# A change to a kernel

A Trainium2 kernel in Tile. Each change is traced through the code before it is run; then its result is given, and at the end why.

## The inputs

The reference program's inputs, by name, type and shape:

~~~text
x: float32 [128, 128, 256]
adj: float32 [128, 128, 128]
L0_gnn_w_se: float32 [3, 256]
L0_gnn_b_se: float32 [3]
L0_gnn_conv1_w: float32 [256, 256, 1]
L0_gnn_bn1_g: float32 [256]
L0_gnn_bn1_b: float32 [256]
L0_gnn_bn1_m: float32 [256]
L0_gnn_bn1_v: float32 [256]
L0_gnn_conv2_w: float32 [256, 256, 17]
L0_gnn_bn2_g: float32 [256]
L0_gnn_bn2_b: float32 [256]
L0_gnn_bn2_m: float32 [256]
L0_gnn_bn2_v: float32 [256]
L0_gnn_w_msg: float32 [256, 256]
L0_gnn_b_msg: float32 [256]
L0_gnn_w_ih: float32 [768, 512]
L0_gnn_b_ih: float32 [768]
L0_gnn_w_hh: float32 [768, 256]
L0_gnn_b_hh: float32 [768]
L1_gnn_W1: float32 [5, 256, 512]
L1_gnn_b1: float32 [5, 512]
L1_gnn_W2: float32 [5, 512, 256]
L1_gnn_b2: float32 [5, 256]
L1_gnn_fusion_w: float32 [5]
~~~

## The kernel

This version passes the check below. Parts that the changes do not touch are left out, as marked.

~~~python
from contextlib import ExitStack
import numpy as np
import concourse.bass as bass
import concourse.tile as tile
from concourse import mybir
from concourse._compat import with_exitstack
FP = mybir.dt.float32
AF = mybir.ActivationFunctionType
ALU = mybir.AluOpType
PSUM = bass.MemoryType.PSUM
DRAM = bass.MemoryType.DRAM
B, N, D = 128, 128, 256
TAPS, PAD = 17, 8
HID = 512
EPS = 1e-5
P = 128
GB = 4
NQ = B // GB
F = 48
OB = F - TAPS + 1
NB = N // OB
BG = P // NB
BQ = BG // GB
NBAT = B // BG
NF = F // 2 - 1
NSLOT = 72
HB = NB // 2 * F
SB = 16
QS = SB // GB
NBLK = B // SB
GROUPS = [list(range(25)), list(range(9)), [0, 9, 10, 11, 12, 13, 14],
          [6, 7, 8, 12, 13, 14], [3, 4, 5, 9, 10, 11]]
NG = len(GROUPS)
SIZES = [len(g) for g in GROUPS]
OFFS = [sum(SIZES[:i]) for i in range(NG)]
NR = sum(SIZES)
NN = 25
RP = 64
WIDE = 32
def _runs():
    out = []
    for g, nodes in enumerate(GROUPS):
        i = 0
        while i < len(nodes):
            j = i
            while j + 1 < len(nodes) and nodes[j + 1] == nodes[j] + 1:
                j += 1
            out.append((OFFS[g] + i, nodes[i], j - i + 1))
            i = j + 1
    return out
# ... lines 51 to 53 left out
    tap = np.zeros((TAPS, NSLOT))
# ... lines 55 to 82 left out
    fwd, inv, tap = _fourier()
# ... lines 84 to 103 left out
        for role, factors in roles.items():
# ... lines 105 to 120 left out
    at, o = {}, 0
    for name, a in parts.items():
        at[name] = (o, o + a.shape[1])
        o += a.shape[1]
    return np.concatenate(list(parts.values()), 1).astype(np.float32), at
CONSTS, CAT = _constants()
VECS = [("bn1_g", 2), ("bn1_b", 2), ("bn1_m", 2), ("bn1_v", 2), ("bn2_g", 2), ("bn2_b", 2),
# ... lines 128 to 132 left out
NVEC = _o
class Lane:
    def __init__(self, programs, ahead=1, weight=1.0):
        self.waiting, self.ahead, self.weight = list(programs), ahead, weight
        self.running = []
        self.done = 0.0
    def fill(self, now):
        while self.waiting and len(self.running) < self.ahead:
            self.running.append([self.waiting.pop(0), now])
        return bool(self.running)
    def first(self):
        return min(self.running, key=lambda r: r[1])
class Order:
    def __init__(self):
        self.now = 0.0
    def run(self, *lanes, until=None):
        for lane in lanes:
            lane.done = 0.0
        while True:
            live = [lane for lane in lanes if lane.fill(self.now)]
            if not live or (until is not None and until not in live):
                return
            live.sort(key=lambda lane: lane.done / lane.weight)
            picks = [(lane, lane.first()) for lane in live]
            lane, r = next((p for p in picks if p[1][1] <= self.now),
                           min(picks, key=lambda p: p[1][1]))
            self.now = max(self.now, r[1])
            step = next(r[0], None)
            if step is None:
                lane.running.remove(r)
                continue
            self.now += step[0]
            lane.done += step[0]
            r[1] = self.now + step[1]
@with_exitstack
def kernel_body(ctx: ExitStack, tc: tile.TileContext, x, adj, consts, vecs, w_se, conv1_w,
# ... lines 169 to 171 left out
    dr = ctx.enter_context(tc.tile_pool(name="dr", bufs=1, space=DRAM))
    cp = ctx.enter_context(tc.tile_pool(name="cp", bufs=1))
    wp = ctx.enter_context(tc.tile_pool(name="wp", bufs=1))
    f2 = ctx.enter_context(tc.tile_pool(name="f2", bufs=2))
    pacc = ctx.enter_context(tc.tile_pool(name="pacc", bufs=4, space=PSUM))
    ptmp = ctx.enter_context(tc.tile_pool(name="ptmp", bufs=4, space=PSUM))
    hTd = [dr.tile([P, 2, 512], FP, name=f"hTd{q}") for q in range(NQ)]
    wfd = dr.tile([NSLOT, D, D], FP, name="wfd")
    yd = [dr.tile([P, F, D], FP, name=f"yd{b}") for b in range(NBAT)]
    x1d = [dr.tile([SB, WIDE, D], FP, name=f"x1d{b}") for b in range(NBLK)]
    cst = cp.tile([P, CONSTS.shape[1]], FP, name="cst")
    nc.scalar.dma_start(out=cst, in_=consts)
    vec = cp.tile([P, NVEC], FP, name="vec")
    nc.scalar.dma_start(out=vec, in_=vecs)
    def c(name):
        a, b = CAT[name]
        return cst[:, a:b]
    def v(name, i=None):
        a, b = VAT[name]
        return vec[:, a:b] if i is None else vec[:, a + i:a + i + 1]
    ident = c("ident")
    fwd, inv = c("fwd"), c("inv")
    def weight(pool, src, shape, pattern, name, eng, **kw):
        t = pool.tile(shape, FP, name=name)
        eng.dma_start(out=t, in_=src.rearrange(pattern, p=P, **kw))
        return t
    c1w = weight(wp, conv1_w, [P, 2, D], "(k p) o -> p k o", "c1w", nc.scalar)
    wse = weight(wp, w_se, [P, 2, 67], "(k p) o -> p k o", "wse", nc.scalar)
    wmsg = weight(wp, w_msg, [P, 2, D], "(k p) o -> p k o", "wmsg", nc.scalar)
    bmsg = cp.tile([P, D], FP, name="bmsg")
    nc.scalar.dma_start(out=bmsg, in_=b_msg.partition_broadcast(P))
    scl, sft = {}, {}
    for bn in ("bn1", "bn2"):
        s = cp.tile([P, 2], FP, name=f"s_{bn}")
        nc.vector.tensor_scalar(s, v(bn + "_v"), EPS, None, op0=ALU.add)
        nc.gpsimd.tensor_tensor(s, s, c("mhalf")[:, :2], ALU.pow)
        nc.vector.tensor_mul(s, s, v(bn + "_g"))
        t = cp.tile([P, 2], FP, name=f"t_{bn}")
        nc.vector.tensor_mul(t, v(bn + "_m"), s)
        nc.vector.tensor_sub(t, v(bn + "_b"), t)
        scl[bn], sft[bn] = s, t
    brz = cp.tile([P, 4], FP, name="brz")
    nc.vector.tensor_add(brz, v("b_ih")[:, 0:4], v("b_hh")[:, 0:4])
    prow = ptmp.tile([P, 4, P], FP, tag="tmp", name="prow")
    for i, a in enumerate((scl["bn1"][:, 0:1], scl["bn1"][:, 1:2], sft["bn1"][:, 0:1],
                           sft["bn1"][:, 1:2])):
        wide = f2.tile([P, P], FP, tag="wide", name=f"wide{i}")
        nc.vector.tensor_copy(wide, a.to_broadcast([P, P]))
        nc.tensor.matmul(prow[:, i], wide, ident, start=True, stop=True)
    brow = cp.tile([P, D], FP, name="brow")
    nc.vector.tensor_copy(brow, prow[:, 2:4].rearrange("p a c -> p (a c)"))
    for k in range(2):
        nc.vector.tensor_mul(c1w[:, k], c1w[:, k], prow[:, 0:2].rearrange("p a c -> p (a c)"))
    wse9 = wp.tile([P, 2, WIDE], FP, name="wse9")
    nc.vector.memset(wse9, 0.0)
    for role in range(3):
        nc.vector.tensor_copy(wse9[:, :, 3 * role:3 * role + 3], wse[:, :, :3])
    pbs = ptmp.tile([P, 512], FP, tag="tmp", name="pbs")
    nc.tensor.matmul(pbs[:, :1], c("sel"), v("b_se"), start=True, stop=True)
    bse = cp.tile([P, 1], FP, name="bse")
    nc.vector.tensor_copy(bse, pbs[:, :1])
    emb = c("emb")
    embb = cp.tile([P, 4], FP, name="embb")
    nc.vector.scalar_tensor_tensor(embb, emb[:, 4:8], bse, emb[:, 8:12],
                                   op0=ALU.mult, op1=ALU.add)
    def layernorm(dst, src, tag):
        st = f2.tile([P, 4, 6], FP, tag=tag + "st", name="st")
        mv = f2.tile([P, 4, 2], FP, tag=tag + "mv", name="mv")
        rs = f2.tile([P, 4], FP, tag=tag + "rs", name="rs")
        for t in range(4):
            nc.vector.bn_stats(st[:, t], src[:, t])
            nc.vector.bn_aggr(mv[:, t], st[:, t])
        nc.vector.tensor_scalar(rs, mv[:, :, 1], EPS, None, op0=ALU.add)
        nc.gpsimd.tensor_tensor(rs, rs, c("mhalf")[:, :4], ALU.pow)
        for t in range(4):
            nc.vector.tensor_scalar(dst[:, t], src[:, t], mv[:, t, 0:1], rs[:, t:t + 1],
                                    op0=ALU.subtract, op1=ALU.mult)
    lab = ExitStack()
    ab = lab.enter_context(tc.tile_pool(name="ab", bufs=2, side="right"))
    xf = lab.enter_context(tc.tile_pool(name="xf", bufs=1, side="right"))
    X = xf.tile([P, 2, F, P], FP, name="X")
    XA, LOADED, A_DONE, B_DONE, G_DONE, C_DONE = {}, set(), set(), set(), {-1}, set()
    def load_x(t, q):
        for j in range(GB):
            nc.sync.dma_start(out=t[j * WIDE:(j + 1) * WIDE],
                              in_=x[q * GB + j].rearrange("(t n) c -> n t c", n=WIDE))
    def load_xa(q):
        LOADED.add(q)
        XA[q] = ab.tile([P, 4, D], FP, tag="xa", name=f"xa{q}", bufs=3)
        load_x(XA[q], q)
    def stage_a(q):
        while q // BQ and q // BQ - 1 not in B_DONE:
            yield 0.0, 1.0
        for n in (q, q + 1):
            if n not in LOADED and n < NQ and n // BQ == q // BQ:
                load_xa(n)
        yield 0.0, 3.0 if q % BQ == 0 else 0.0
        xn = XA.pop(q)
        layernorm(xn, xn, "a")
        yield 0.0, 8.0
        hT = ab.tile([P, 2, 512], FP, tag="hTa", name=f"hTa{q}")
        for cc in range(2):
            ph = ptmp.tile([P, 4, GB, WIDE], FP, tag="tmp", name=f"ph{q}_{cc}")
            for t in range(4):
                nc.tensor.transpose(ph[:, t].rearrange("p j n -> p (j n)"),
                                    xn[:, t, cc * P:(cc + 1) * P], ident)
            nc.scalar.activation(
                hT[:, cc].rearrange("p (j t n) -> p t j n", j=GB, t=4), ph, AF.Relu)
        yield 0.9, 2.5
        nc.gpsimd.dma_start(out=hTd[q], in_=hT)
        h1 = ab.tile([P, GB, D], FP, tag="h1", name=f"h1{q}")
        for h in range(2):
            pc = ptmp.tile([P, 2, D], FP, tag="tmp", name=f"pc{q}_{h}")
            for i in range(2):
                for k in range(2):
                    nc.tensor.matmul(pc[:, i], hT[:, k, (2 * h + i) * N:(2 * h + i + 1) * N],
                                     c1w[:, k], start=(k == 0), stop=(k == 1))
            s = slice(2 * h, 2 * h + 2)
            nc.vector.tensor_tensor(h1[:, s], pc, brow[:, None, :].to_broadcast([P, 2, D]),
                                    ALU.add)
            nc.gpsimd.tensor_scalar(h1[:, s], h1[:, s], 0.0, None, op0=ALU.max)
            yield 1.75, 2.5 * h
        for h in range(2):
            for k in range(2):
                pf = ptmp.tile([P, 2, D], FP, tag="tmp", name=f"pf{q}_{k}_{h}")
                for i in range(2):
                    nc.tensor.matmul(pf[:, i, :F * NB], h1[:, 2 * h + i, k * P:(k + 1) * P],
                                     fwd, start=True, stop=True)
                g0 = (q % BQ * GB + 2 * h) * NB
                dst = X[:, k, :, g0:g0 + 2 * NB].rearrange("p f (g b) -> p f g b", b=NB)
                src = pf[:, :, :F * NB].rearrange("p g (f b) -> p f g b", b=NB)
                if k == 0:
                    nc.vector.tensor_copy(dst, src)
                else:
                    nc.scalar.activation(dst, src, AF.Copy)
            yield 1.3, 0.0
        A_DONE.add(q)
    def load_taps(tw):
        wts = []
        for n in range(4):
            wt = tw.tile([P, 16, D], FP, tag="wt", name=f"wt{n}", bufs=4)
            src = conv2_w.rearrange("(r n i) t o -> n t r i o", r=4, n=4)[n]
            for r in range(4):
                nc.sync.dma_start(out=wt[32 * r:32 * r + 16], in_=src[:16, r])
            nc.sync.dma_start(out=wt[16::32], in_=src[16])
            wts.append(wt)
        return wts
    def tap_weights(tw, wts):
        for n in range(4):
            for m in range(8):
                st = tw.tile([NSLOT, 4, 512], FP, tag="ws", name=f"ws{n}_{m}")
                for r in range(4):
                    pw = pacc.tile([P, 512], FP, tag="acc", name=f"pw{n}_{m}_{r}")
                    rows = slice(32 * r, 32 * r + TAPS)
                    nc.tensor.matmul(
                        pw[:NSLOT], c("tap")[rows],
                        wts[n][rows, 2 * m:2 * m + 2].rearrange("t i o -> t (i o)"),
                        start=True, stop=True)
                    if r == 3:
                        nc.vector.tensor_copy(st[:, r], pw[:NSLOT])
                    else:
                        nc.scalar.activation(st[:, r], pw[:NSLOT], AF.Copy)
                i0 = 16 * n + 2 * m
                nc.gpsimd.dma_start(
                    out=wfd.rearrange("s (r i) o -> s r i o", r=4)[:, :, i0:i0 + 2],
                    in_=st.rearrange("s r (i o) -> s r i o", i=2))
                yield 0.9, 1.2
    def stage_b(bat):
        while not all(q in A_DONE for q in range(bat * BQ, (bat + 1) * BQ)):
            yield 0.0, 0.5
        WF = {}
        def load_w(f):
            w = WF[f] = xf.tile([P, 2, 3, D], FP, tag="wf", name=f"wf{bat}_{f}", bufs=3)
            a, n = (0, 2) if f == 0 else (3 * f - 1, 3)
            for k in range(2):
                nc.sync.dma_start(out=w[:, k, :n],
                                  in_=wfd[a:a + n, k * P:(k + 1) * P].rearrange("s p o -> p s o"))
        XS = {}
        def add_x(f):
            XS[f] = xf.tile([P, 2, P], FP, tag="xs", name=f"xs{bat}_{f}", bufs=3)
            nc.gpsimd.tensor_tensor(XS[f], X[:, :, 2 * f], X[:, :, 2 * f + 1], ALU.add)
        for f in range(2):
            load_w(f)
        add_x(1)
        yield 0.0, 2.0
        late = None
        for f in range(NF + 1):
            if f + 2 <= NF:
                load_w(f + 2)
                add_x(f + 2)
            w = WF.pop(f)
            y = xf.tile([P, 2, D], FP, tag="y", name=f"y{bat}_{f}", bufs=3)
            if f == 0:
                pa = pacc.tile([P, 2, D], FP, tag="acc", name=f"pa{bat}_{f}")
                for s in range(2):
                    for k in range(2):
                        nc.tensor.matmul(pa[:, s], X[:, k, s], w[:, k, s],
                                         start=(k == 0), stop=(k == 1))
                nc.vector.tensor_copy(y, pa)
            else:
                pa = pacc.tile([P, D], FP, tag="acc", name=f"pa{bat}_{f}")
                pb = pacc.tile([P, 2, D], FP, tag="acc", name=f"pb{bat}_{f}")
                xs = XS.pop(f)
                for k in range(2):
                    nc.tensor.matmul(pa, xs[:, k], w[:, k, 0], start=(k == 0), stop=(k == 1))
                for s, part in ((0, 1), (1, 0)):
                    for k in range(2):
                        nc.tensor.matmul(pb[:, s], X[:, k, 2 * f + part], w[:, k, 1 + s],
                                         start=(k == 0), stop=(k == 1))
                pac = f2.tile([P, D], FP, tag="pac", name=f"pac{bat}_{f}")
                nc.scalar.activation(pac, pa, AF.Copy)
                nc.vector.tensor_tensor(y, pac[:, None, :].to_broadcast([P, 2, D]), pb, ALU.add)
            if late is not None:
                nc.gpsimd.dma_start(out=yd[bat][:, 2 * f - 2:2 * f], in_=late)
            late = y
            yield 1.7 if f == 0 else 2.6, 1.0
        nc.gpsimd.dma_start(out=yd[bat][:, F - 2:F], in_=late)
        B_DONE.add(bat)
    IN, X1 = {}, {}
    def load_c(q):
        hT = io.tile([P, 2, 512], FP, tag="hT", name=f"hT{q}")
        nc.sync.dma_start(out=hT, in_=hTd[q])
        ad = io.tile([P, GB, N], FP, tag="adj", name=f"adj{q}")
        nc.sync.dma_start(out=ad, in_=adj[q * GB:(q + 1) * GB].rearrange("b n m -> n b m"))
        IN[q] = [hT, ad]
    def load_c2(q):
        yt = io.tile([HB, 2 * GB, D], FP, tag="yt", name=f"yt{q}")
        x0 = q % BQ * 2 * GB
        nc.sync.dma_start(
            out=yt, in_=yd[q // BQ].rearrange("(x b) f c -> (b f) x c", b=NB // 2)
            [:, x0:x0 + 2 * GB])
        xt = io.tile([P, 4, D], FP, tag="xt", name=f"xt{q}")
        load_x(xt, q)
        IN[q] += [yt, xt]
    def stage_c(q):
        while q - 1 not in G_DONE:
            yield 0.0, 0.5
        if q == 0:
            load_c(0)
            yield 0.0, 4.0
        hT, ad = IN[q][:2]
        if q + 1 < NQ:
            load_c(q + 1)
        pse = ptmp.tile([P, 512], FP, tag="tmp", name=f"pse{q}")
# ... lines 416 to 419 left out
        ef = fr.tile([P, 4, N], FP, tag="r", name=f"ef{q}")
# ... lines 421 to 427 left out
        lr = fr.tile([P, 2, N], FP, tag="lr", name=f"lr{q}")
        nc.gpsimd.tensor_tensor(lr, ef[:, 0::2], ef[:, 1::2], ALU.mult)
        yield 0.5, 0.0
        msgs = []
        for h in range(2):
            pm = ptmp.tile([P, 2, D], FP, tag="tmp", name=f"pm{q}_{h}")
# ... lines 434 to 438 left out
            msg = fr.tile([P, 2, D], FP, tag=f"msg{h}", name=f"msg{q}_{h}")
# ... lines 440 to 443 left out
        pds = [(ptmp, pacc)[i % 2].tile([P, N], FP, tag=("tmp", "acc")[i % 2], name=f"pd{q}_{i}")
               for i in range(GB)]
        pt = ptmp.tile([P, GB, N], FP, tag="tmp", name=f"pt{q}")
        aT = fr.tile([P, GB, N], FP, tag="z", name=f"aT{q}")
# ... lines 448 to 456 left out
        xm = fr.tile([P, 2, 512], FP, tag="xnmp", name=f"xnmp{q}")
        for h in range(2):
            px = ptmp.tile([P, 2, 2, N], FP, tag="tmp", name=f"px{q}_{h}")
# ... lines 460 to 466 left out
        while q // BQ not in B_DONE:
# ... lines 468 to 471 left out
        yt, xt = IN.pop(q)[2:]
        xc = fr.tile([P, 2, 512], FP, tag="xc", name=f"xc{q}")
        for co in range(2):
            pc = pacc.tile([P, 512], FP, tag="acc", name=f"pi{q}_{co}")
# ... lines 476 to 478 left out
            nc.vector.scalar_tensor_tensor(xc[:, co], pc, scl["bn2"][:, co:co + 1], hT[:, co],
                                           op0=ALU.mult, op1=ALU.add)
# ... lines 481 to 485 left out
        go = fr.tile([P, 2, 512], FP, tag="go", name=f"go{q}")
        def gate(ps, col, ih, hh):
            ops = []
            if hh:
                ops += [(whh[:, k, col:col + P], hT[:, k]) for k in range(2)]
            if ih:
                ops += [(wih[:, i, col:col + P], a) for i, a in xin]
            for i, (w, a) in enumerate(ops):
                nc.tensor.matmul(ps, w, a, start=(i == 0), stop=(i == len(ops) - 1))
        for dc in range(2):
            pr = pacc.tile([P, 512], FP, tag="acc", name=f"pr{q}_{dc}")
            gate(pr, dc * P, True, True)
            r = fr.tile([P, 512], FP, tag="r", name=f"r{q}_{dc}")
            nc.scalar.activation(r, pr, AF.Sigmoid, bias=brz[:, dc:dc + 1])
            yield 5.2, 0.0
            ph = pacc.tile([P, 512], FP, tag="acc", name=f"pg{q}_{dc}")
            gate(ph, 2 * D + dc * P, False, True)
            nc.vector.scalar_tensor_tensor(r, ph, v("b_hh", 4 + dc), r, op0=ALU.add, op1=ALU.mult)
            yield 1.75, 0.0
            pn = pacc.tile([P, 512], FP, tag="acc", name=f"pn{q}_{dc}")
# ... lines 506 to 509 left out
            pz = pacc.tile([P, 512], FP, tag="acc", name=f"pz{q}_{dc}")
            gate(pz, D + dc * P, True, True)
            z = fr.tile([P, 512], FP, tag="z", name=f"z{q}_{dc}")
            nc.scalar.activation(z, pz, AF.Sigmoid, bias=brz[:, 2 + dc:3 + dc])
            d = fr.tile([P, 512], FP, tag="d", name=f"d{q}_{dc}")
# ... lines 515 to 523 left out
        for h in range(2):
            po = ptmp.tile([P, 2, D], FP, tag="tmp", name=f"po{q}_{h}")
# ... lines 526 to 544 left out
    S, B1_DONE, P_DONE, Y_DONE = {}, set(), set(), set()
    def setup_1():
        while NBAT - 1 not in B_DONE:
            yield 0.0, 1.0
        lab.close()
        pool = S["pool"] = ctx.enter_context(
            tc.tile_pool(name="l1", bufs=1, side="right", reuse_waits="tile"))
        S["pool2"] = ctx.enter_context(
            tc.tile_pool(name="l2", bufs=2, side="right", reuse_waits="tile"))
        b2s = pool.tile([NG, D], FP, name="b2s")
        nc.sync.dma_start(out=b2s, in_=b2)
        fus = pool.tile([P, NG], FP, name="fus")
        nc.sync.dma_start(out=fus, in_=fusion_w.partition_broadcast(P))
        S["w1"] = weight(pool, W1, [P, 5, 2, HID], "g (k p) o -> p g k o", "w1", nc.sync)
        S["w2"] = weight(pool, W2, [P, 5, 4, D], "g (k p) o -> p g k o", "w2", nc.sync)
        at2 = S["at2"] = [pool.tile([P, SB // 2, 2, RP], FP, name=f"at2{i}") for i in range(2)]
        r4 = S["r4"] = [pool.tile([P, QS, GB, NR], FP, name=f"r4{i}") for i in range(2)]
        S["yz"] = pool.tile([P, 2, SB, RP], FP, name="yz")
        S["b1"] = pool.tile([NN, SB, RP], FP, name="b1")
        for t in (*at2, *r4, S["yz"], S["b1"]):
            nc.gpsimd.memset(t, 0.0)
        yield 0.0, 12.0
        fmx = pool.tile([P, 1], FP, name="fmx")
        nc.vector.reduce_max(fmx, fus, axis=mybir.AxisListType.X)
        nc.vector.tensor_scalar(fus, fus, fmx, None, op0=ALU.subtract)
        nc.scalar.activation(fus, fus, AF.Exp)
        fsm = pool.tile([P, 1], FP, name="fsm")
        nc.vector.reduce_sum(fsm, fus, axis=mybir.AxisListType.X)
        nc.vector.reciprocal(fsm, fsm)
        nc.vector.tensor_scalar(fus, fus, fsm, None, op0=ALU.mult)
        nc.vector.tensor_mul(fus, fus, c("grp"))
        wrow = pool.tile([P, 1], FP, name="wrow")
        nc.vector.reduce_sum(wrow, fus, axis=mybir.AxisListType.X)
        s2w = S["s2w"] = pool.tile([P, 2 * WIDE], FP, name="s2w")
        nc.vector.tensor_scalar(s2w, c("s2"), wrow, None, op0=ALU.mult)
        b2row = S["b2row"] = pool.tile([P, D], FP, name="b2row")
        pb2 = ptmp.tile([P, 512], FP, tag="tmp", name="pb2")
        nc.tensor.matmul(pb2[:, :D], c("grpt")[:NG], b2s, start=True, stop=True)
        nc.vector.tensor_copy(b2row, pb2[:, :D])
        last = NBLK - 1
        X1[last] = S["pool2"].tile([P, QS, D], FP, tag="x1l", name=f"x1_{last}", bufs=1)
        P_DONE.add(-1)
        B1_DONE.add(-1)
        Y_DONE.add(-1)
        yield 0.5, 0.0
    def rows_of_x(blk, wait=True):
        ready = all(q in C_DONE for q in range(blk * QS, (blk + 1) * QS))
        if blk in S or not (wait or ready and blk - 1 in Y_DONE):
            return
        while not (all(q in C_DONE for q in range(blk * QS, (blk + 1) * QS))
                   and blk - 1 in Y_DONE):
            yield 0.0, 0.5
        if blk not in X1:
# ... lines 598 to 600 left out
        x1h = S[blk] = pool2.tile([P, QS, D], FP, tag="x1h", name=f"x1h{blk}", bufs=1)
        layernorm(x1h, X1[blk], "b")
        nc.gpsimd.tensor_scalar(x1h, x1h, 0.0, None, op0=ALU.max)
        yield 0.0, 8.0 if wait else 0.0
    def load_x1(blk):
        X1[blk] = S["pool2"].tile([P, QS, D], FP, tag="x1", name=f"x1_{blk}")
        for j in range(GB):
            nc.sync.dma_start(out=X1[blk][j * WIDE:(j + 1) * WIDE],
                              in_=x1d[blk].rearrange("(q j) n c -> j n q c", j=GB)[j])
    def prepare(blk):
# ... lines 611 to 614 left out
        aj = pool2.tile([NN, SB, NN], FP, tag="aj", name=f"aj{blk}")
        nc.sync.dma_start(out=aj, in_=adj[blk * SB:(blk + 1) * SB, :NN, :NN]
                          .rearrange("b n m -> n b m"))
        if blk not in X1 and all(q in C_DONE for q in range(blk * QS, (blk + 1) * QS)):
# ... lines 619 to 624 left out
        dg = pool2.tile([NN, SB, NG], FP, tag="dg", name=f"dg{blk}")
# ... lines 626 to 629 left out
        pa = ptmp.tile([P, SB // 2, RP], FP, tag="tmp", name=f"pa{blk}")
# ... lines 631 to 633 left out
        ac = pool.tile([P, SB // 2, RP], FP, tag="ac", name=f"ac{blk}")
        nc.vector.tensor_mul(ac, pa, c("same")[:, None, :].to_broadcast([P, SB // 2, RP]))
        pdg = ptmp.tile([P, SB // 2, 2, NG], FP, tag="tmp", name=f"pdg{blk}")
        nc.tensor.matmul(pdg.rearrange("p a s g -> p (a s g)"), c("et")[:NN],
                         dg.rearrange("n b g -> n (b g)"), start=True, stop=True)
        dsel = pool.tile([P, SB // 2, 2 * NG], FP, tag="dsel", name=f"dsel{blk}")
        nc.vector.tensor_mul(dsel, pdg.rearrange("p a s g -> p a (s g)"),
                             c("sgrp")[:, None, :].to_broadcast([P, SB // 2, 2 * NG]))
        dm = pool.tile([P, SB // 2], FP, tag="dm", name=f"dm{blk}")
        zo = pool.tile([P, SB // 2], FP, tag="zo", name=f"zo{blk}")
# ... lines 644 to 646 left out
        nc.gpsimd.tensor_tensor(dm, dm, c("mhalf"), ALU.pow)
        nc.gpsimd.tensor_mul(zo, zo, dm)
        nc.gpsimd.tensor_sub(dm, dm, zo)
        yield 2.0, 3.0
        yield from rows_of_x(blk, wait=False)
        dd = pool.tile([P, SB // 2, RP], FP, tag="dd", name=f"dd{blk}")
        nc.vector.tensor_mul(dd, c("diag")[:, None, :].to_broadcast([P, SB // 2, RP]),
# ... lines 654 to 656 left out
        pg = ptmp.tile([P, SB // 2, RP], FP, tag="tmp", name=f"pg{blk}")
# ... lines 658 to 662 left out
        pr4 = ptmp.tile([P, QS, 2, RP], FP, tag="tmp", name=f"pr4{blk}")
# ... lines 664 to 671 left out
    def block(blk):
        while not (blk in P_DONE and blk - 1 in B1_DONE):
# ... lines 674 to 677 left out
        for q in range(QS):
            py = ptmp.tile([P, 2, GB, NR], FP, tag="tmp", name=f"py{blk}_{q}")
# ... lines 680 to 686 left out
        hs = {}
        def first(g):
            n, o = SIZES[g], OFFS[g]
            hh = hs[g] = pool.tile([P, 4, SB, n], FP, tag="hh", name=f"hh{blk}_{g}", bufs=2)
            for m in range(4):
                ph = pacc.tile([P, SB, n], FP, tag="acc", name=f"ph1{blk}_{g}_{m}")
                for k in range(2):
                    nc.tensor.matmul(ph, w1[:, g, k, m * P:(m + 1) * P],
                                     yz[:, k, :, o:o + n], start=(k == 0), stop=(k == 1))
                nc.scalar.activation(hh[:, m], ph, AF.Relu, bias=v("b1", g * 4 + m))
        def second(g):
            n, o = SIZES[g], OFFS[g]
            for cc in range(2):
                pz = pacc.tile([P, SB, n], FP, tag="acc", name=f"pz1{blk}_{g}_{cc}")
                for m in range(4):
                    nc.tensor.matmul(pz, w2[:, g, m, cc * P:(cc + 1) * P], hs[g][:, m],
                                     start=(m == 0), stop=(m == 3))
                nc.vector.tensor_copy(yz[:, cc, :, o:o + n], pz)
# ... lines 705 to 711 left out
        zts = {}
        def turn(q):
            pz = ptmp.tile([P, 2, D], FP, tag="tmp", name=f"pzt{blk}_{q}")
            for a in range(2):
                for cc in range(2):
                    b0 = q * GB + 2 * a
                    nc.tensor.transpose(
                        pz[:, a, cc * P:(cc + 1) * P],
                        yz[:, cc, b0:b0 + 2, :].rearrange("p s r -> p (s r)"), ident)
            zt = zts[q] = pool.tile([P, 2, D], FP, tag="zt", name=f"zt{blk}_{q}", bufs=4)
            nc.scalar.activation(zt, pz, AF.Copy)
        def gather(q):
            zt = zts[q]
            pg2 = ptmp.tile([P, 2, D], FP, tag="tmp", name=f"pg2{blk}_{q}")
            for a in range(2):
                nc.tensor.matmul(pg2[:, a], at2[:, 2 * q + a].rearrange("p s r -> p (s r)"),
                                 zt[:, a], start=True, stop=True)
            nc.vector.tensor_tensor(zt, pg2, b2row[:, None, :].to_broadcast([P, 2, D]), ALU.add)
            nc.scalar.activation(zt, zt, AF.Relu)
        def fuse(q):
            zt = zts.pop(q)
            pf = ptmp.tile([P, D], FP, tag="tmp", name=f"pfu{blk}_{q}")
            for a in range(2):
                nc.tensor.matmul(pf[a * 2 * WIDE:(a + 1) * 2 * WIDE], s2w, zt[:, a],
                                 start=True, stop=True)
            nc.vector.tensor_add(x1[:, q], x1[:, q], pf)
        for q in range(QS):
            turn(q)
            yield 0.45, 0.2
        for q in range(QS):
            gather(q)
            yield 0.9, 0.2
        B1_DONE.add(blk)
        for q in range(QS):
            fuse(q)
            yield 0.5, 0.0 if q < QS - 1 else 1.0
# ... lines 748 to 751 left out
    order = Order()
    with tc.tile_pool(name="tw", bufs=2) as tw:
        load_xa(0)
        load_xa(1)
        taps = load_taps(tw)
        order.run(Lane([stage_a(q) for q in range(BQ)], ahead=2), Lane([tap_weights(tw, taps)]))
    wg = ctx.enter_context(tc.tile_pool(name="wg", bufs=1, reuse_waits="tile"))
    io = ctx.enter_context(tc.tile_pool(name="io", bufs=2, reuse_waits="tile"))
    fr = ctx.enter_context(tc.tile_pool(name="fr", bufs=1, reuse_waits="tile"))
    wih = weight(wg, w_ih, [P, 4, 3 * D], "(k p) o -> p k o", "wih", nc.scalar)
    whh = weight(wg, w_hh, [P, 2, 3 * D], "(k p) o -> p k o", "whh", nc.scalar)
    first, second = [stage_b(0)], [setup_1()]
    for bat in range(1, NBAT):
        first += [stage_a(q) for q in range(bat * BQ, (bat + 1) * BQ)] + [stage_b(bat)]
    for blk in range(NBLK):
        second += [prepare(blk), block(blk)]
    groups = Lane([stage_c(q) for q in range(NQ)], ahead=2)
    side = Lane(first, ahead=2, weight=0.5)
    order.run(groups, side, until=side)
    order.run(groups, Lane(second, ahead=2, weight=0.4))
def _columns(a):
    return a.reshape(-1, P).T
def kernel(**inputs):
    import concourse.bacc as _bacc
    from concourse.bass_utils import run_bass_kernel_spmd as _run
    i0 = {k[len("L0_gnn_"):]: np.asarray(a) for k, a in inputs.items() if k.startswith("L0_gnn_")}
    i1 = {k[len("L1_gnn_"):]: np.asarray(a) for k, a in inputs.items() if k.startswith("L1_gnn_")}
    w_se = np.zeros((D, 67), np.float32)
    vecs = np.zeros((P, NVEC), np.float32)
    for n, _ in VECS:
        a, b = VAT[n]
        if n == "b_se":
            for k in (0, 32, 64):
                vecs[k:k + 3, a] = i0[n]
                w_se[:, k:k + 3] = i0["w_se"].T
        else:
            vecs[:, a:b] = _columns((i0[n] if n in i0 else i1[n]).reshape(-1))
    arrays = {
        "x": np.asarray(inputs["x"]), "adj": np.asarray(inputs["adj"]), "consts": CONSTS,
        "vecs": vecs, "w_se": w_se, "conv1_w": i0["conv1_w"][:, :, 0].T,
        "conv2_w": i0["conv2_w"].transpose(1, 2, 0), "w_msg": i0["w_msg"].T, "b_msg": i0["b_msg"],
# ... lines 793 to 797 left out
    args = [nc.dram_tensor(k, a.shape, mybir.dt.from_np(a.dtype), kind="ExternalInput").ap()
            for k, a in arrays.items()]
    args.append(nc.dram_tensor("out", (B, N, D), FP, kind="ExternalOutput").ap())
# ... lines 801 to 805 left out
~~~

## The check

Each version is built for the chip and then run in the instruction-level simulator with its race detector on. The run must end, and the outputs must be finite and agree with the reference within bounds. A version can fail by a data race, a semaphore race, a deadlock, NaN or inf, wrong values, a read of memory that it has not written, or a refusal by the build. The simulator fills memory that was never written with NaN and refuses most reads of bytes that still belong to an earlier tile. Tile gives a tile its slot at its first write; tiles of one tag take their slots in the order in which the code first writes them, while other ready work may be reordered; a deadlock over slots is found when the kernel is built. The race detector takes semaphore waits and drains, with what follows from them, as order. Queue order serves between TensorE's matmuls and transposes, except in the row-tile case below; on another engine it does not order a compute instruction's write after an earlier compute instruction's read, whatever the distance. It also counts as data races, when nothing orders them, two engines on one PSUM bank and 32-partition quadrant, reads included; two matmuls from different row tiles of one tiling mode into one bank and quadrant; and two Pool instructions in which different Q7 cores both read or both write the same 16 partitions, the cores being counted from each operand's start partition. A wait on an engine's compute instruction covers its earlier compute instructions. Most reads of SBUF or PSUM bytes last written under another tensor's name are refused, padding included.

## Change 1, to the kernel above

~~~diff
--- before.py
+++ after.py
@@ -24,6 +24,8 @@
 NBAT = B // BG
 NF = F // 2 - 1
 NSLOT = 72
+NPART = 8
+CQ, CR = D // 4, D // 16
 HB = NB // 2 * F
 SB = 16
 QS = SB // GB
@@ -172,11 +174,14 @@
     dr = ctx.enter_context(tc.tile_pool(name="dr", bufs=1, space=DRAM))
     cp = ctx.enter_context(tc.tile_pool(name="cp", bufs=1))
     wp = ctx.enter_context(tc.tile_pool(name="wp", bufs=1))
+    io = ctx.enter_context(tc.tile_pool(name="io", bufs=2))
+    fr = ctx.enter_context(tc.tile_pool(name="fr", bufs=1))
     f2 = ctx.enter_context(tc.tile_pool(name="f2", bufs=2))
     pacc = ctx.enter_context(tc.tile_pool(name="pacc", bufs=4, space=PSUM))
     ptmp = ctx.enter_context(tc.tile_pool(name="ptmp", bufs=4, space=PSUM))
     hTd = [dr.tile([P, 2, 512], FP, name=f"hTd{q}") for q in range(NQ)]
-    wfd = dr.tile([NSLOT, D, D], FP, name="wfd")
+    wfd = dr.tile([P, NPART, NSLOT, CQ], FP, name="wfd")
+    xmd = [dr.tile([P, 2, 512], FP, name=f"xmd{q}") for q in range(BQ)]
     yd = [dr.tile([P, F, D], FP, name=f"yd{b}") for b in range(NBAT)]
     x1d = [dr.tile([SB, WIDE, D], FP, name=f"x1d{b}") for b in range(NBLK)]
     cst = cp.tile([P, CONSTS.shape[1]], FP, name="cst")
@@ -196,44 +201,16 @@
         eng.dma_start(out=t, in_=src.rearrange(pattern, p=P, **kw))
         return t
     c1w = weight(wp, conv1_w, [P, 2, D], "(k p) o -> p k o", "c1w", nc.scalar)
-    wse = weight(wp, w_se, [P, 2, 67], "(k p) o -> p k o", "wse", nc.scalar)
+    wse = weight(wp, w_se, [P, 2, 3], "(k p) o -> p k o", "wse", nc.scalar)
     wmsg = weight(wp, w_msg, [P, 2, D], "(k p) o -> p k o", "wmsg", nc.scalar)
     bmsg = cp.tile([P, D], FP, name="bmsg")
     nc.scalar.dma_start(out=bmsg, in_=b_msg.partition_broadcast(P))
     scl, sft = {}, {}
-    for bn in ("bn1", "bn2"):
-        s = cp.tile([P, 2], FP, name=f"s_{bn}")
-        nc.vector.tensor_scalar(s, v(bn + "_v"), EPS, None, op0=ALU.add)
-        nc.gpsimd.tensor_tensor(s, s, c("mhalf")[:, :2], ALU.pow)
-        nc.vector.tensor_mul(s, s, v(bn + "_g"))
-        t = cp.tile([P, 2], FP, name=f"t_{bn}")
-        nc.vector.tensor_mul(t, v(bn + "_m"), s)
-        nc.vector.tensor_sub(t, v(bn + "_b"), t)
-        scl[bn], sft[bn] = s, t
     brz = cp.tile([P, 4], FP, name="brz")
-    nc.vector.tensor_add(brz, v("b_ih")[:, 0:4], v("b_hh")[:, 0:4])
-    prow = ptmp.tile([P, 4, P], FP, tag="tmp", name="prow")
-    for i, a in enumerate((scl["bn1"][:, 0:1], scl["bn1"][:, 1:2], sft["bn1"][:, 0:1],
-                           sft["bn1"][:, 1:2])):
-        wide = f2.tile([P, P], FP, tag="wide", name=f"wide{i}")
-        nc.vector.tensor_copy(wide, a.to_broadcast([P, P]))
-        nc.tensor.matmul(prow[:, i], wide, ident, start=True, stop=True)
     brow = cp.tile([P, D], FP, name="brow")
-    nc.vector.tensor_copy(brow, prow[:, 2:4].rearrange("p a c -> p (a c)"))
-    for k in range(2):
-        nc.vector.tensor_mul(c1w[:, k], c1w[:, k], prow[:, 0:2].rearrange("p a c -> p (a c)"))
     wse9 = wp.tile([P, 2, WIDE], FP, name="wse9")
-    nc.vector.memset(wse9, 0.0)
-    for role in range(3):
-        nc.vector.tensor_copy(wse9[:, :, 3 * role:3 * role + 3], wse[:, :, :3])
-    pbs = ptmp.tile([P, 512], FP, tag="tmp", name="pbs")
-    nc.tensor.matmul(pbs[:, :1], c("sel"), v("b_se"), start=True, stop=True)
-    bse = cp.tile([P, 1], FP, name="bse")
-    nc.vector.tensor_copy(bse, pbs[:, :1])
+    embb = cp.tile([P, 4], FP, name="embb")
     emb = c("emb")
-    embb = cp.tile([P, 4], FP, name="embb")
-    nc.vector.scalar_tensor_tensor(embb, emb[:, 4:8], bse, emb[:, 8:12],
-                                   op0=ALU.mult, op1=ALU.add)
     def layernorm(dst, src, tag):
         st = f2.tile([P, 4, 6], FP, tag=tag + "st", name="st")
         mv = f2.tile([P, 4, 2], FP, tag=tag + "mv", name="mv")
@@ -246,9 +223,40 @@
         for t in range(4):
             nc.vector.tensor_scalar(dst[:, t], src[:, t], mv[:, t, 0:1], rs[:, t:t + 1],
                                     op0=ALU.subtract, op1=ALU.mult)
+    def fold():
+        for bn in ("bn1", "bn2"):
+            s = cp.tile([P, 2], FP, name=f"s_{bn}")
+            nc.vector.tensor_scalar(s, v(bn + "_v"), EPS, None, op0=ALU.add)
+            nc.gpsimd.tensor_tensor(s, s, c("mhalf")[:, :2], ALU.pow)
+            nc.vector.tensor_mul(s, s, v(bn + "_g"))
+            t = cp.tile([P, 2], FP, name=f"t_{bn}")
+            nc.vector.tensor_mul(t, v(bn + "_m"), s)
+            nc.vector.tensor_sub(t, v(bn + "_b"), t)
+            scl[bn], sft[bn] = s, t
+        nc.vector.tensor_add(brz, v("b_ih")[:, 0:4], v("b_hh")[:, 0:4])
+        prow = ptmp.tile([P, 4, P], FP, tag="tmp", name="prow")
+        for i, a in enumerate((scl["bn1"][:, 0:1], scl["bn1"][:, 1:2], sft["bn1"][:, 0:1],
+                               sft["bn1"][:, 1:2])):
+            wide = f2.tile([P, P], FP, tag="wide", name=f"wide{i}")
+            nc.vector.tensor_copy(wide, a.to_broadcast([P, P]))
+            nc.tensor.matmul(prow[:, i], wide, ident, start=True, stop=True)
+        nc.vector.tensor_copy(brow, prow[:, 2:4].rearrange("p a c -> p (a c)"))
+        for k in range(2):
+            nc.vector.tensor_mul(c1w[:, k], c1w[:, k], prow[:, 0:2].rearrange("p a c -> p (a c)"))
+        nc.vector.memset(wse9, 0.0)
+        for role in range(3):
+            nc.vector.tensor_copy(wse9[:, :, 3 * role:3 * role + 3], wse[:, :, :3])
+        pbs = ptmp.tile([P, 512], FP, tag="tmp", name="pbs")
+        nc.tensor.matmul(pbs[:, :1], c("sel"), v("b_se"), start=True, stop=True)
+        bse = cp.tile([P, 1], FP, name="bse")
+        nc.vector.tensor_copy(bse, pbs[:, :1])
+        nc.vector.scalar_tensor_tensor(embb, emb[:, 4:8], bse, emb[:, 8:12],
+                                       op0=ALU.mult, op1=ALU.add)
+        yield 1.5, 0.0
     lab = ExitStack()
     ab = lab.enter_context(tc.tile_pool(name="ab", bufs=2, side="right"))
     xf = lab.enter_context(tc.tile_pool(name="xf", bufs=1, side="right"))
+    LATE = {}
     X = xf.tile([P, 2, F, P], FP, name="X")
     XA, LOADED, A_DONE, B_DONE, G_DONE, C_DONE = {}, set(), set(), set(), {-1}, set()
     def load_x(t, q):
@@ -306,50 +314,66 @@
                     nc.scalar.activation(dst, src, AF.Copy)
             yield 1.3, 0.0
         A_DONE.add(q)
-    def load_taps(tw):
+    def tap_weights():
+        mid = ExitStack()
+        tw = mid.enter_context(tc.tile_pool(name="tw", bufs=2))
         wts = []
-        for n in range(4):
-            wt = tw.tile([P, 16, D], FP, tag="wt", name=f"wt{n}", bufs=4)
-            src = conv2_w.rearrange("(r n i) t o -> n t r i o", r=4, n=4)[n]
+        def load(n):
+            wt = tw.tile([P, CR, P], FP, tag="wt", name=f"wt{n}", bufs=3)
             for r in range(4):
-                nc.sync.dma_start(out=wt[32 * r:32 * r + 16], in_=src[:16, r])
-            nc.sync.dma_start(out=wt[16::32], in_=src[16])
+                nc.sync.dma_start(out=wt[32 * r:32 * r + 16], in_=conv2_w[n, r, :16])
+            nc.sync.dma_start(out=wt[16::32], in_=conv2_w[n, :, 16])
             wts.append(wt)
-        return wts
-    def tap_weights(tw, wts):
-        for n in range(4):
-            for m in range(8):
-                st = tw.tile([NSLOT, 4, 512], FP, tag="ws", name=f"ws{n}_{m}")
+        for n in range(3):
+            load(n)
+        yield 0.0, 4.0
+        for n in range(NPART):
+            ws = tw.tile([P, NSLOT, CQ], FP, tag="ws", name=f"ws{n}")
+            for c0, c1 in ((0, 6), (6, 11), (11, 16)):
+                pws = [pacc.tile([P, c1 - c0, NSLOT], FP, tag="acc", name=f"pw{n}_{c0}_{r}")
+                       for r in range(4)]
+                for i in range(c0, c1):
+                    for r in range(4):
+                        rows = slice(32 * r, 32 * r + TAPS)
+                        nc.tensor.matmul(pws[r][:, i - c0], wts[n][rows, i], c("tap")[rows],
+                                         start=True, stop=True)
                 for r in range(4):
-                    pw = pacc.tile([P, 512], FP, tag="acc", name=f"pw{n}_{m}_{r}")
-                    rows = slice(32 * r, 32 * r + TAPS)
-                    nc.tensor.matmul(
-                        pw[:NSLOT], c("tap")[rows],
-                        wts[n][rows, 2 * m:2 * m + 2].rearrange("t i o -> t (i o)"),
-                        start=True, stop=True)
-                    if r == 3:
-                        nc.vector.tensor_copy(st[:, r], pw[:NSLOT])
+                    dst = ws[:, :, r * CR + c0:r * CR + c1].rearrange("p s c -> p c s")
+                    if r == 1:
+                        nc.vector.tensor_copy(dst, pws[r])
                     else:
-                        nc.scalar.activation(st[:, r], pw[:NSLOT], AF.Copy)
-                i0 = 16 * n + 2 * m
-                nc.gpsimd.dma_start(
-                    out=wfd.rearrange("s (r i) o -> s r i o", r=4)[:, :, i0:i0 + 2],
-                    in_=st.rearrange("s r (i o) -> s r i o", i=2))
-                yield 0.9, 1.2
+                        nc.scalar.activation(dst, pws[r], AF.Copy)
+                yield 1.3, 1.5
+            nc.gpsimd.dma_start(out=wfd[:, n], in_=ws)
+            if n + 3 < NPART:
+                load(n + 3)
+        mid.close()
+        wg = ctx.enter_context(tc.tile_pool(name="wg", bufs=1, reuse_waits="tile"))
+        LATE["wih"] = weight(wg, w_ih, [P, 4, 3 * D], "(k p) o -> p k o", "wih", nc.sync)
+        LATE["whh"] = weight(wg, w_hh, [P, 2, 3 * D], "(k p) o -> p k o", "whh", nc.sync)
+        LATE["io"] = ctx.enter_context(tc.tile_pool(name="io2", bufs=2, reuse_waits="tile"))
+        LATE["xf"] = lab.enter_context(
+            tc.tile_pool(name="xw", bufs=3, side="right", reuse_waits="tile"))
     def stage_b(bat):
         while not all(q in A_DONE for q in range(bat * BQ, (bat + 1) * BQ)):
             yield 0.0, 0.5
-        WF = {}
+        while "xf" not in LATE:
+            yield 0.0, 0.5
+        if bat == 0:
+            yield 0.0, 12.0
+        WF, xf = {}, LATE["xf"]
         def load_w(f):
-            w = WF[f] = xf.tile([P, 2, 3, D], FP, tag="wf", name=f"wf{bat}_{f}", bufs=3)
+            w = WF[f] = xf.tile([P, NPART, 3, CQ], FP, tag="wf", name=f"wf{bat}_{f}")
             a, n = (0, 2) if f == 0 else (3 * f - 1, 3)
-            for k in range(2):
-                nc.sync.dma_start(out=w[:, k, :n],
-                                  in_=wfd[a:a + n, k * P:(k + 1) * P].rearrange("s p o -> p s o"))
+            nc.sync.dma_start(out=w[:, :, :n], in_=wfd[:, :, a:a + n])
         XS = {}
         def add_x(f):
-            XS[f] = xf.tile([P, 2, P], FP, tag="xs", name=f"xs{bat}_{f}", bufs=3)
+            XS[f] = xf.tile([P, 2, P], FP, tag="xs", name=f"xs{bat}_{f}")
             nc.gpsimd.tensor_tensor(XS[f], X[:, :, 2 * f], X[:, :, 2 * f + 1], ALU.add)
+        def product(ps, xk, f, s):
+            for k in range(2):
+                nc.tensor.matmul(ps.rearrange("p (o c) -> p o c", c=CQ), xk(k),
+                                 WF[f][:, 4 * k:4 * k + 4, s], start=(k == 0), stop=(k == 1))
         for f in range(2):
             load_w(f)
         add_x(1)
@@ -359,25 +383,19 @@
             if f + 2 <= NF:
                 load_w(f + 2)
                 add_x(f + 2)
-            w = WF.pop(f)
-            y = xf.tile([P, 2, D], FP, tag="y", name=f"y{bat}_{f}", bufs=3)
+            y = xf.tile([P, 2, D], FP, tag="y", name=f"y{bat}_{f}")
             if f == 0:
                 pa = pacc.tile([P, 2, D], FP, tag="acc", name=f"pa{bat}_{f}")
                 for s in range(2):
-                    for k in range(2):
-                        nc.tensor.matmul(pa[:, s], X[:, k, s], w[:, k, s],
-                                         start=(k == 0), stop=(k == 1))
+                    product(pa[:, s], lambda k: X[:, k, s], f, s)
                 nc.vector.tensor_copy(y, pa)
             else:
                 pa = pacc.tile([P, D], FP, tag="acc", name=f"pa{bat}_{f}")
                 pb = pacc.tile([P, 2, D], FP, tag="acc", name=f"pb{bat}_{f}")
                 xs = XS.pop(f)
-                for k in range(2):
-                    nc.tensor.matmul(pa, xs[:, k], w[:, k, 0], start=(k == 0), stop=(k == 1))
+                product(pa, lambda k: xs[:, k], f, 0)
                 for s, part in ((0, 1), (1, 0)):
-                    for k in range(2):
-                        nc.tensor.matmul(pb[:, s], X[:, k, 2 * f + part], w[:, k, 1 + s],
-                                         start=(k == 0), stop=(k == 1))
+                    product(pb[:, s], lambda k: X[:, k, 2 * f + part], f, 1 + s)
                 pac = f2.tile([P, D], FP, tag="pac", name=f"pac{bat}_{f}")
                 nc.scalar.activation(pac, pa, AF.Copy)
                 nc.vector.tensor_tensor(y, pac[:, None, :].to_broadcast([P, 2, D]), pb, ALU.add)
@@ -387,31 +405,27 @@
             yield 1.7 if f == 0 else 2.6, 1.0
         nc.gpsimd.dma_start(out=yd[bat][:, F - 2:F], in_=late)
         B_DONE.add(bat)
-    IN, X1 = {}, {}
+    IN, X1, N_DONE = {}, {}, set()
     def load_c(q):
         hT = io.tile([P, 2, 512], FP, tag="hT", name=f"hT{q}")
         nc.sync.dma_start(out=hT, in_=hTd[q])
-        ad = io.tile([P, GB, N], FP, tag="adj", name=f"adj{q}")
-        nc.sync.dma_start(out=ad, in_=adj[q * GB:(q + 1) * GB].rearrange("b n m -> n b m"))
+        if q in N_DONE:
+            ad = fr.tile([P, 2, 512], FP, tag="xnmp", name=f"xms{q}", bufs=2)
+            nc.sync.dma_start(out=ad, in_=xmd[q])
+        else:
+            ad = io.tile([P, GB, N], FP, tag="adj", name=f"adj{q}")
+            nc.sync.dma_start(out=ad, in_=adj[q * GB:(q + 1) * GB].rearrange("b n m -> n b m"))
         IN[q] = [hT, ad]
     def load_c2(q):
-        yt = io.tile([HB, 2 * GB, D], FP, tag="yt", name=f"yt{q}")
+        yt = LATE["io"].tile([HB, 2 * GB, D], FP, tag="yt", name=f"yt{q}")
         x0 = q % BQ * 2 * GB
         nc.sync.dma_start(
             out=yt, in_=yd[q // BQ].rearrange("(x b) f c -> (b f) x c", b=NB // 2)
             [:, x0:x0 + 2 * GB])
-        xt = io.tile([P, 4, D], FP, tag="xt", name=f"xt{q}")
+        xt = LATE["io"].tile([P, 4, D], FP, tag="xt", name=f"xt{q}")
         load_x(xt, q)
         IN[q] += [yt, xt]
-    def stage_c(q):
-        while q - 1 not in G_DONE:
-            yield 0.0, 0.5
-        if q == 0:
-            load_c(0)
-            yield 0.0, 4.0
-        hT, ad = IN[q][:2]
-        if q + 1 < NQ:
-            load_c(q + 1)
+    def neighbours(q, hT, ad, xm):
         pse = ptmp.tile([P, 512], FP, tag="tmp", name=f"pse{q}")
         for k in range(2):
             for j in range(GB):
@@ -426,7 +440,7 @@
                 nc.scalar.activation(ef[:, i], pse[:, :N], AF.Identity, scale=emb[:, i:i + 1],
                                      bias=embb[:, i:i + 1])
         lr = fr.tile([P, 2, N], FP, tag="lr", name=f"lr{q}")
-        nc.gpsimd.tensor_tensor(lr, ef[:, 0::2], ef[:, 1::2], ALU.mult)
+        nc.vector.tensor_tensor(lr, ef[:, 0::2], ef[:, 1::2], ALU.mult)
         yield 0.5, 0.0
         msgs = []
         for h in range(2):
@@ -454,7 +468,6 @@
             nc.scalar.activation(aT[:, j], pds[j], AF.Exp)
         nc.vector.tensor_mul(aT, aT, pt)
         yield 0.9, 3.0
-        xm = fr.tile([P, 2, 512], FP, tag="xnmp", name=f"xnmp{q}")
         for h in range(2):
             px = ptmp.tile([P, 2, 2, N], FP, tag="tmp", name=f"px{q}_{h}")
             for i in range(2):
@@ -464,6 +477,36 @@
             nc.vector.tensor_copy(xm[:, :, h * 256:(h + 1) * 256],
                                   px.rearrange("p d i n -> p d (i n)"))
             yield 0.9, 0.0
+    def early(q):
+        while q not in A_DONE:
+            yield 0.0, 0.5
+        if q == 0:
+            load_c(0)
+            yield 0.0, 6.0
+        hT, ad = IN.pop(q)
+        if q + 1 < BQ and q + 1 in A_DONE:
+            load_c(q + 1)
+        xm = fr.tile([P, 2, 512], FP, tag="xnmp", name=f"xnmp{q}", bufs=2)
+        yield from neighbours(q, hT, ad, xm)
+        nc.gpsimd.dma_start(out=xmd[q], in_=xm)
+        if q + 1 < BQ and q + 1 not in IN:
+            while q + 1 not in A_DONE:
+                yield 0.0, 0.5
+            load_c(q + 1)
+            yield 0.0, 6.0
+        N_DONE.add(q)
+    def stage_c(q):
+        while q - 1 not in G_DONE:
+            yield 0.0, 0.5
+        if q == 0:
+            load_c(0)
+            yield 0.0, 4.0
+        hT, xm = IN[q][:2]
+        if q + 1 < NQ:
+            load_c(q + 1)
+        if q >= BQ:
+            ad, xm = xm, fr.tile([P, 2, 512], FP, tag="xnmp", name=f"xnmp{q}", bufs=2)
+            yield from neighbours(q, hT, ad, xm)
         while q // BQ not in B_DONE:
             yield 0.0, 1.0
         if len(IN[q]) == 2:
@@ -483,6 +526,7 @@
         if q + 1 < NQ and (q + 1) // BQ in B_DONE:
             load_c2(q + 1)
         xin = [(2, xm[:, 0]), (3, xm[:, 1]), (0, xc[:, 0]), (1, xc[:, 1])]
+        wih, whh = LATE["wih"], LATE["whh"]
         go = fr.tile([P, 2, 512], FP, tag="go", name=f"go{q}")
         def gate(ps, col, ih, hh):
             ops = []
@@ -687,7 +731,8 @@
         hs = {}
         def first(g):
             n, o = SIZES[g], OFFS[g]
-            hh = hs[g] = pool.tile([P, 4, SB, n], FP, tag="hh", name=f"hh{blk}_{g}", bufs=2)
+            hh = hs[g] = pool.tile([P, 4, SB, n], FP, tag="hh0" if g == 0 else "hh",
+                                   name=f"hh{blk}_{g}", bufs=1 if g == 0 else 2)
             for m in range(4):
                 ph = pacc.tile([P, SB, n], FP, tag="acc", name=f"ph1{blk}_{g}_{m}")
                 for k in range(2):
@@ -718,7 +763,7 @@
                     nc.tensor.transpose(
                         pz[:, a, cc * P:(cc + 1) * P],
                         yz[:, cc, b0:b0 + 2, :].rearrange("p s r -> p (s r)"), ident)
-            zt = zts[q] = pool.tile([P, 2, D], FP, tag="zt", name=f"zt{blk}_{q}", bufs=4)
+            zt = zts[q] = pool.tile([P, 2, D], FP, tag="zt", name=f"zt{blk}_{q}", bufs=3)
             nc.scalar.activation(zt, pz, AF.Copy)
         def gather(q):
             zt = zts[q]
@@ -735,32 +780,21 @@
                 nc.tensor.matmul(pf[a * 2 * WIDE:(a + 1) * 2 * WIDE], s2w, zt[:, a],
                                  start=True, stop=True)
             nc.vector.tensor_add(x1[:, q], x1[:, q], pf)
-        for q in range(QS):
-            turn(q)
-            yield 0.45, 0.2
-        for q in range(QS):
-            gather(q)
-            yield 0.9, 0.2
-        B1_DONE.add(blk)
-        for q in range(QS):
-            fuse(q)
-            yield 0.5, 0.0 if q < QS - 1 else 1.0
+        for what, q in ((turn, 0), (turn, 1), (turn, 2), (gather, 0), (gather, 1), (fuse, 0),
+                        (turn, 3), (gather, 2), (fuse, 1), (gather, 3), (fuse, 2), (fuse, 3)):
+            what(q)
+            if (what, q) == (gather, QS - 1):
+                B1_DONE.add(blk)
+            yield {turn: 0.45, gather: 0.9, fuse: 0.5}[what], 0.5
         for j in range(GB):
             nc.gpsimd.dma_start(
                 out=out[blk * SB:(blk + 1) * SB, :WIDE].rearrange("(q j) n c -> j n q c", j=GB)[j],
                 in_=x1[j * WIDE:(j + 1) * WIDE])
     order = Order()
-    with tc.tile_pool(name="tw", bufs=2) as tw:
-        load_xa(0)
-        load_xa(1)
-        taps = load_taps(tw)
-        order.run(Lane([stage_a(q) for q in range(BQ)], ahead=2), Lane([tap_weights(tw, taps)]))
-    wg = ctx.enter_context(tc.tile_pool(name="wg", bufs=1, reuse_waits="tile"))
-    io = ctx.enter_context(tc.tile_pool(name="io", bufs=2, reuse_waits="tile"))
-    fr = ctx.enter_context(tc.tile_pool(name="fr", bufs=1, reuse_waits="tile"))
-    wih = weight(wg, w_ih, [P, 4, 3 * D], "(k p) o -> p k o", "wih", nc.scalar)
-    whh = weight(wg, w_hh, [P, 2, 3 * D], "(k p) o -> p k o", "whh", nc.scalar)
-    first, second = [stage_b(0)], [setup_1()]
+    load_xa(0)
+    order.run(Lane([stage_a(q) for q in range(BQ)] + [stage_b(0)], ahead=2),
+              Lane([fold(), tap_weights()] + [early(q) for q in range(BQ)]))
+    first, second = [], [setup_1()]
     for bat in range(1, NBAT):
         first += [stage_a(q) for q in range(bat * BQ, (bat + 1) * BQ)] + [stage_b(bat)]
     for blk in range(NBLK):
@@ -776,20 +810,18 @@
     from concourse.bass_utils import run_bass_kernel_spmd as _run
     i0 = {k[len("L0_gnn_"):]: np.asarray(a) for k, a in inputs.items() if k.startswith("L0_gnn_")}
     i1 = {k[len("L1_gnn_"):]: np.asarray(a) for k, a in inputs.items() if k.startswith("L1_gnn_")}
-    w_se = np.zeros((D, 67), np.float32)
     vecs = np.zeros((P, NVEC), np.float32)
     for n, _ in VECS:
         a, b = VAT[n]
         if n == "b_se":
-            for k in (0, 32, 64):
-                vecs[k:k + 3, a] = i0[n]
-                w_se[:, k:k + 3] = i0["w_se"].T
+            vecs[:3, a] = i0[n]
         else:
             vecs[:, a:b] = _columns((i0[n] if n in i0 else i1[n]).reshape(-1))
     arrays = {
         "x": np.asarray(inputs["x"]), "adj": np.asarray(inputs["adj"]), "consts": CONSTS,
-        "vecs": vecs, "w_se": w_se, "conv1_w": i0["conv1_w"][:, :, 0].T,
-        "conv2_w": i0["conv2_w"].transpose(1, 2, 0), "w_msg": i0["w_msg"].T, "b_msg": i0["b_msg"],
+        "vecs": vecs, "w_se": i0["w_se"].T, "conv1_w": i0["conv1_w"][:, :, 0].T,
+        "conv2_w": i0["conv2_w"].reshape(4, 4, CR, 2, P, TAPS).transpose(3, 0, 1, 5, 2, 4)
+        .reshape(NPART, 4, TAPS, CR, P), "w_msg": i0["w_msg"].T, "b_msg": i0["b_msg"],
         "w_ih": i0["w_ih"].T, "w_hh": i0["w_hh"].T, "W1": i1["W1"], "W2": i1["W2"],
         "b2": i1["b2"], "fusion_w": i1["fusion_w"],
     }
~~~

### Trace

1. Hunks, in diff order.
   - New constants `NPART = 8`, `CQ = 64`, `CR = 16`.
   - Pools `io` and `fr` open early. `wfd` becomes `[P, 8, 72, 64]`, and `xmd` is new in DRAM.
   - `wse` has 3 columns. The batch-norm, `prow`, `wse9` and `bse` work moves into the generator `fold()`.
   - `tap_weights` is rewritten: pool `tw` is opened and closed inside it, then `wg`, `io2` and `xw` are opened.
   - `stage_b` reads the new `wfd` layout through `product`.
   - `load_c`, `neighbours`, `early` and `stage_c` are split around `xmd`. Tag `xnmp` has two slots, and `lr` moves to VectorE.
   - In `block`: tag `hh0`, `zt` with three slots, a new turn/gather/fuse order.
   - Driver lanes and host arrays change.

2. Weight layout. The host reshapes output channels to (4, 4, 16) and inputs to (2, 128), and transposes to (k, a, r, t, c, p). So n = 4k + a, and o = 64a + 16r + c. `wts[n][rows, i]` is [17, 128] and `c("tap")[rows]` is [17, 72], so the product is [128 inputs, 72 slots], which fits `pws[r][:, i - c0]`. The copy goes to column `r * CR + c0`, so `ws[p, s, 16r + c]` is right, and `wfd[:, n]` stores it. `product` takes `WF[f][:, 4 * k:4 * k + 4, s]`, [128, 4, 64], which is o = 64a + column for that k. The values agree with the old ones. Slots: f = 23 gives a = 68, read to 70, within 72. The f = 0 load writes only two of the three slots, and only s = 0, 1 are read.

3. Unwritten bytes? `wt` partitions 32r to 32r+15 come from one DMA each, and 16, 48, 80, 112 from `wt[16::32]`. Every matmul takes 17 rows from 32r, all written. The chunks 0–6, 6–11, 11–16 cover all 16 columns for each r, so `ws` is full before `nc.gpsimd.dma_start(out=wfd[:, n], in_=ws)`.

4. Row tiles into one bank? The four values of r start at partitions 0, 32, 64, 96, so they are different row tiles. Each has its own `pws[r]`: 6·72·4 = 1728 bytes, one padded bank, four `acc` slots. For the next chunk, a bank may pass from one r to another. Its new write waits for the evacuating copy, which waited for the old matmul; that is a semaphore chain and does not rest on queue order. The PSUM page of the Trainium skill requires synchronisation between row tiles, and this chain supplies it. `start=True` on each clears bank bits only, and no product accumulates over two matmuls, so nothing is lost. While `tap_weights` runs, `stage_a` uses `ptmp` only; `stage_b` waits on `"xf" not in LATE`, and `early` comes later in the same lane of `ahead=1`. No other holder of `acc` can starve the four tiles.

5. Is `fold` traced before its readers? At now = 0, `stage_a(0)` loads and sleeps to 3.0. `stage_a(1)` loads 2, then runs its layernorm and sleeps to 8. Lane 0's earliest is now 3.0, so `fold` is picked at 0 and traced whole. `c1w` and `brow` are first read by `stage_a` after that. `early` and `stage_c` read `wse9`, `embb` and `scl` later still. The layernorm needs only `cst`.

6. Pool stack. `tw` is the last pool on the left when `mid.close()` runs; `wg` and `io2` follow it there with `reuse_waits="tile"`. `xw` is pushed on the right under `lab` with the same option, and `lab.close()` removes it before `l1`. `wih` is loaded on SP into former `tw` bytes; its waits point to instructions traced earlier, so no cycle appears in trace order.

7. Space. Left side grows by one `xnmp` slot, 4096 bytes, and `wse` falls from 536 to 24 bytes, about 512 saved. In the last phase `hh` goes from 2·6400 = 12800 to 6400 + 2·2304 = 11008, saving 1792; `zt` saves 2048. Total saving 4352 against 4096, so that phase shrinks. The middle phase grows by about 3584: its right side is `ab` 28672 + `X` 49152 + `xw` 27648 = 105472, while the printed tiles of the old `l1` and `l2` add to about 116000 over the same left side. It fits. During taps, `tw` is 3·8192 + 2·18432 = 61440, less than `wg` + `io2` + `xw` (70656). No overflow.

8. `xmd` path. `early(0)` loads `hT` and `adj`, pops `IN[0]`, loads 1, runs `neighbours`, stores `xmd[0]`, sets `N_DONE`. `early(7)` loads nothing further, so `IN` ends empty. `stage_c(0)` then calls `load_c(0)`, which reads `xmd[0]` into `xms0`; `load_c(1)` gives `xms1`. `stage_c(1)`, after `G_DONE` holds 0, loads `xms2` into the slot of `xms0`. `hT`, with two slots, already has that lifetime. The line that adds to `G_DONE` is left out. At q = 7, `load_c(8)` loads `adj`; at q = 8, `ad, xm = xm, fr.tile(...)` evaluates the right side first, so `ad` is the adjacency. Both DRAM directions go through tiles whose accesses Tile orders.

9. New operands. `lr` on VectorE multiplies two SBUF views starting at partition 0, so the differing-quadrant hazard does not arise. VectorE's `pws[1]` copy has one PSUM input. ScalarE copies PSUM to strided SBUF. All legal.

10. `zt` with three slots? Order: turn 0, 1, 2, gather 0, 1, fuse 0, turn 3. The fourth tile needs slot 0, whose last reader, fuse 0, is traced before. `B1_DONE` is added after gather 3, which follows every `turn`, so the next block's `yz` writes come later. Fuses 2 and 3 remain, with 0.5 delays, while the next block must first go through its four-trip `py` loop and five groups. Closed as far as printed. For `hh`, dropping group 0 from the sequence only relaxes the two-slot demand; `hh0` needs the previous block's `second(0)`.

11. `b_se` now fills rows 0–2 only. `wse9` reads only the first three columns, so the dropped `wse` columns are dead in the printed lines. Whether `sel` uses rows 32 and 64 is in `_constants`, left out; no guess is made.

12. Weighing: no fault found in the printed lines. The riskiest new access is the row-tiled write into recycled `acc` banks, closed by one `pws[r]` tile per row tile and the evacuation waits. Residual doubt rests on `sel` and the pools opened inside a generator. Forecast: the version is expected to pass.

Verdict before the run: it passes the check (chance of passing: 75 in 100).

### Result

The version passed the check.

## Why change 1 passed

A near version deadlocked:

~~~text
DeadlockException: Deadlock detected!
Tile xms1_2525 (needed by I-2526, InstDMACopy from kernel.py::414) is waiting for a slot of tag 'xnmp' of pool 'fr' (bufs=1); all of that tag's slots are held by xms0_2472.
If the tiles on a line above must be live at the same time, raise bufs= for their tag or give some of them another tag.
  line 836, in kernel: with tile.TileContext(nc) as tc:
~~~

From that version to this one (the hunks that bear on the fault; 3 others are left out):

~~~diff
--- before.py
+++ after.py
@@ -411,5 +411,5 @@
         nc.sync.dma_start(out=hT, in_=hTd[q])
         if q in N_DONE:
-            ad = fr.tile([P, 2, 512], FP, tag="xnmp", name=f"xms{q}")
+            ad = fr.tile([P, 2, 512], FP, tag="xnmp", name=f"xms{q}", bufs=2)
             nc.sync.dma_start(out=ad, in_=xmd[q])
         else:
@@ -487,5 +487,5 @@
         if q + 1 < BQ and q + 1 in A_DONE:
             load_c(q + 1)
-        xm = fr.tile([P, 2, 512], FP, tag="xnmp", name=f"xnmp{q}")
+        xm = fr.tile([P, 2, 512], FP, tag="xnmp", name=f"xnmp{q}", bufs=2)
         yield from neighbours(q, hT, ad, xm)
         nc.gpsimd.dma_start(out=xmd[q], in_=xm)
@@ -506,5 +506,5 @@
             load_c(q + 1)
         if q >= BQ:
-            ad, xm = xm, fr.tile([P, 2, 512], FP, tag="xnmp", name=f"xnmp{q}")
+            ad, xm = xm, fr.tile([P, 2, 512], FP, tag="xnmp", name=f"xnmp{q}", bufs=2)
             yield from neighbours(q, hT, ad, xm)
         while q // BQ not in B_DONE:
~~~

The easiest place to break is tag `xnmp` in `stage_c`. `stage_c(0)` takes `hT, xm = IN[q][:2]`, so `xm` is `xms0`, and at once calls `load_c(q + 1)`, which writes `xms1`. But `xms0` is still read much later, by `gate` through `xin = [(2, xm[:, 0]), (3, xm[:, 1]), ...`. The two tiles must therefore be live together, and `bufs=2` at the three `xnmp` sites allows it.

The near version lacked `bufs=2` there. Its message names exactly this pair: `xms1_2525`, needed by the `InstDMACopy` I-2526, waits while `xms0_2472` holds the only slot. The rule is in the check: a tile gets its slot at its first write, and tiles of a tag are first written in code order. The likely closing edge is the SP queue: the `xms1` load is traced before the `yt` load of `load_c2(0)`, also on `nc.sync`, and the last gates of group 0 need `xc`, made from `yt`. The message does not print that edge, and the lines by `if len(IN[q]) == 2:` are left out.

With two slots, `xms2` is loaded in `stage_c(1)`, after `while q - 1 not in G_DONE` has let group 0 go. At q = 8 `xnmp8` replaces a tile of an earlier group.

On a chip. No chip run of this version is shown, and a pass in the simulator leaves that open.

The trace in hindsight. The forecast was right. Step 8 decided it, by following `xms0`, `xms1` and `xms2` and noting that `hT` with two slots "already has that lifetime". It did not say that one slot would deadlock, and step 12 named the `acc` banks as riskiest instead. A false step: step 5, "The layernorm needs only `cst`"; it also reads its `src`, the loaded `xa` tile, though nothing that `fold` makes, so the step's conclusion stands. The counts in steps 2, 4 and 7 hold on recount, among them 1728, 105472, 61440 and 4352 against 4096 bytes. Step 8 rested on the left-out line that fills `G_DONE`, step 10 on the unseen parts of `block` and `prepare`, step 11 on `_constants`. The pass settles the doubts about `sel` and about pools opened inside a generator, for this check only.

To carry over. When a prefetch for the next group starts writing a tag whose current tile is read until the end of the present group, check that every `tile()` call of that tag has slots for both, and see which loads queue behind the prefetch.
